# A change to a kernel

A Trainium2 kernel in raw Bass. Each change is traced through the code before it is run; then its result is given, and at the end why.

## The inputs

From the reference program:

~~~python
kernel_name = 'mk_xattn_seq_d2_seqx_r8_9a1179'
~~~

The reference program's inputs, by name, type and shape:

~~~text
x: float32 [4, 256, 256]
ctx_1024: float32 [4, 1601, 128]
mask_BxS2_bk0: bool [4, 1601]
L0_xattn_ln_q_g: float32 [256]
L0_xattn_ln_q_b: float32 [256]
L0_xattn_Wq: float32 [256, 1024]
L0_xattn_Wkv: float32 [128, 2048]
L0_xattn_Wo: float32 [1024, 256]
L0_xattn_attn_gate: float32 [1]
L0_xattn_ln_ff_g: float32 [256]
L0_xattn_ln_ff_b: float32 [256]
L0_xattn_W1: float32 [256, 1024]
L0_xattn_W2: float32 [1024, 256]
L0_xattn_ff_gate: float32 [1]
L1_xattn_W_mem: float32 [256, 128]
L1_xattn_W_gate: float32 [256, 512]
L1_xattn_b_gate: float32 [256]
L1_xattn_norm_w: float32 [256]
~~~

## The kernel

This version passes the check below. Parts that the changes do not touch are left out, as marked.

~~~python
import concourse.bass as bass
from concourse import mybir
from contextlib import ExitStack
import math
F32 = mybir.dt.float32
F32R = mybir.dt.float32r
U8 = mybir.dt.uint8
ACT = mybir.ActivationFunctionType
ALU = mybir.AluOpType
AX = mybir.AxisListType
P = 128
BIG = 2.0 ** 100
RECIPROCAL_PARTS = 4
PAIRS = 8
# ... lines 15 to 53 left out
def cross_attention_kernel(nc, x, media, media_mask, ln_q_g, ln_q_b, Wq, Wkv, Wo, attn_gate,
                           ln_ff_g, ln_ff_b, W1, W2, ff_gate, W_mem, W_gate, b_gate, norm_w, out):
    BATCH, TOK, DIM = x.shape
    KEYS, MED = media.shape[1:]
# ... lines 58 to 60 left out
    QT = TOK // P
    DT = DIM // P
    FT = FF // P
    KT = -(-KEYS // P)
    TAIL = KEYS - (KT - 1) * P
    GROUPS = -(-KT // 2)
    KPAD = KEYS + KEYS % 2
# ... lines 68 to 124 left out
    media_full = media[:, 0:(KT - 1) * P, :].rearrange("b (t p) e -> b p t e", p=P)
    media_tail = media[:, (KT - 1) * P:KEYS, :]
    LANES = 2
    assert BATCH % LANES == 0
    with ExitStack() as ctx:
# ... lines 130 to 149 left out
        nat0 = sb("nat0", [P, KT, MED])
# ... lines 151 to 168 left out
        v = ph("v", [P, 2, KT, 2 * P])
        ring = ph("ring", [P, GROUPS, 2, 2, TOK])
# ... lines 171 to 178 left out
        wo = ph("wo", [P, PAIRS, DIM])
# ... lines 180 to 186 left out
        def spread(offset, name, shape, n, dt=F32):
            size = (4 * math.prod(shape[1:]) + 31) // 32 * 32
            return [at(offset + i * size, f"{name}{i}", shape, dt) for i in range(n)]
        KB = 1024
        MT_SIZE = 4 * KPAD + 24
        MT_AT = 16 * KB + 2 * MT_SIZE
        assert starts["mt"] == MT_AT
        w2, w2_lo = at(0, "w2", [P, FT, DIM]), at(0, "w2_lo", [P, FT, DIM], F32R)
        w2_hi = at(8 * KB, "w2_hi", [P, FT, DIM], F32R)
        nat1 = at(16 * KB, "nat1", [P, KT, MED])
        raw_wg = at(16 * KB + 4 * KT * MED, "raw_wg", [P, DT, 2 * DIM])
        wm = at(20 * KB + 4 * KT * MED, "wm", [P, DT, MED])
        bgate = at(21 * KB + 4 * KT * MED, "bgate", [P, DIM])
        w1, w1_lo = at(MT_AT, "w1", [P, DT, FF]), at(MT_AT, "w1_lo", [P, DT, FF], F32R)
# ... lines 201 to 207 stand in the diff
        ZT_AT = [DEAD_UNREAD, DEAD_UNREAD + 2 * KB, DEAD_V + 10 * KB, DEAD_K + 34 * KB]
        zts = [at(spot, f"t_zt{i}", [P, DT, TOK]) for i, spot in enumerate(ZT_AT)]
# ... lines 210 to 215 stand in the diff
        mts_lo = spread(DEAD_RING + LANES * MT_SIZE, "t_mt_lo", [MED, KPAD], LANES, F32R)
        free = DEAD_RING + 2 * LANES * MT_SIZE
        gms_hi, gms_lo = spread(free, "t_gm_hi", [MED, TOK], LANES, F32R), spread(free + 2 * KB, "t_gm_lo", [MED, TOK], LANES, F32R)
        cxs, gxs, gate_s, fuseds, squares, ress = (
# ... lines 220 to 228 stand in the diff
        psum = ctx.enter_context(nc.psum_tensor("psum", [P, 4096], F32))
        score_set = [psum[:, 1024 * i:1024 * (i + 1)] for i in range(2)]
        aux = [psum[:, 512 * i:512 * (i + 1)] for i in range(4, 8)]
        aux_pair = [psum[:, 1024 * i:1024 * (i + 1)].rearrange("p (h n) -> p h n", h=2) for i in (2, 3)]
        lane_psum = [psum[:, 2048 * lane:2048 * (lane + 1)] for lane in range(LANES)]
        lane_bank = [[lane_psum[lane][:, 512 * i:512 * (i + 1)] for i in range(4)] for lane in range(LANES)]
        assert BANK["A", 6] == 0 and BANK["A", 7] == BANK["R", 7] == 3 and BANK["O", 0] == 2
        turn_psum = [score_set[1][:, 0:512], score_set[1][:, 512:1024], aux[0], aux[1]]
        gate_psum, wctx_psum = score_set[0], aux[0]
        first_hidden = psum[:, 2560:3584]
        ff2_psum = [aux[2], aux[3], aux[2], aux[3]]
# ... lines 240 to 246 stand in the diff
               "o_full": 1,
               "k_hi": NCH * PAIRS, "v_in": GROUPS * PAIRS // 2, "q_hi": PAIRS // 2, "zt_in": 1, "nm_in": PAIRS,
               "p_ready": GROUPS * PAIRS, "od_in": PAIRS, "mt_hi": NCH, "part_in": TUNITS,
               "k_lo": NCH * PAIRS, "m_max": SCORE_STEPS * PAIRS, "m4_ready": PAIRS, "negl_ready": PAIRS,
               "q_lo": PAIRS // 2, "mt_in": TUNITS, "rec_ready": RECIPROCAL_PARTS * PAIRS, "ot_ready": PAIRS,
               "x1_ready": 1, "mt_mixed": NCH, "mt_lo": NCH, "inv_ready": 1, "qs_ready": 1, "var_ready": 1, "z_ready": 1,
               "maskrow_ready": 2, "attention_step": 6, "mask_summed": 1,
# ... lines 254 to 260 stand in the diff
        S.update({(n, lane): sem(f"s_{n}_{lane}") for n in LANE_NAMES for lane in range(LANES)})
        S.update({(n, part): sem(f"s_{n}_{part}") for n in ("wk_in", "wv_in", "wq_in") for part in range(2)})
        TAIL_STEPS = 3 * LANES
        ROUNDS = BATCH // LANES
        def need(eng, name, it, per, k):
            if it * per + k > 0:
                eng.wait_ge(S[name], it * per + k)
        def upto(eng, name, b, k):
            if b * PER[name] + k > 0:
                eng.wait_ge(S[name], b * PER[name] + k)
        def emptied(eng, b, item):
# ... lines 272 to 274 left out
            elif kind == "V":
                upto(eng, "v_in", b, n * GROUPS + item[2] + 1)
# ... lines 277 to 290 left out
        def split_mm(dst, parts):
            for n, (a, m) in enumerate(parts):
                mm = nc.tensor.matmul(dst, a, m, start=(n == 0), stop=(n == len(parts) - 1))
# ... lines 294 to 302 left out
        def _(sp):
            sp.dma_start(mask8[:, 0, :], media_mask[0:1, :].broadcast_to([P, KEYS])).then_inc(S["mask0_in"], 16)
            sp.dma_start(nat0[:, 0:2 * TURN, :], media_full[0, :, 0:2 * TURN, :]).then_inc(S["media0_in"], 16)
            sp.dma_start(nat0[:, 2 * TURN:KT - 1, :], media_full[0, :, 2 * TURN:KT - 1, :]).then_inc(S["media_in"], 16)
            sp.dma_start(nat0[0:TAIL, KT - 1, :], media_tail[0, :, :]).then_inc(S["media_in"], 16)
            wq_v = Wq.rearrange("(t p) n -> p t n", p=P)
            for part, w in enumerate((slice(0, NEAR), slice(NEAR, INNER))):
                sp.dma_start(raw_kv[:, w], Wkv[:, w]).then_inc(S["wk_in", part], 16)
                sp.dma_start(wq[:, :, w], wq_v[:, :, w]).then_inc(S["wq_in", part], 16)
                sp.dma_start(raw_kv[:, INNER:2 * INNER][:, w], Wkv[:, INNER:2 * INNER][:, w]).then_inc(S["wv_in", part], 16)
            sp.dma_start(wo[:, :, :], Wo.rearrange("(t p) n -> p t n", p=P)).then_inc(S["weights_in"], 16)
            for i in range(1, BATCH):
                sp.dma_start(xs[:, i, :, :], x_v[i, :, :, :]).then_inc(S["x_in"], 16)
                sp.dma_start(mask8[:, i, :], media_mask[i:i + 1, :].broadcast_to([P, KEYS])).then_inc(S["x_in"], 16)
# ... lines 317 to 319 left out
            ):
                sp.dma_start(dst, src).then_inc(S["weights_in"], 16)
            for b in range(BATCH - 1):
                upto(sp, "t_full", b, TUNITS)
                sp.dma_start(nat0[:, 0:KT - 1, :], media_full[b + 1, :, :, :]).then_inc(S["media_in"], 16)
                sp.dma_start(nat0[0:TAIL, KT - 1, :], media_tail[b + 1, :, :]).then_inc(S["media_in"], 16)
            upto(sp, "mt_lo", BATCH - 1, NCH)
            upto(sp, "g_full", BATCH - 1, PAIRS // 2)
            sp.dma_start(w1[:, :, :], W1.rearrange("(t p) n -> p t n", p=P)).then_inc(S["w1_in"], 16)
            upto(sp, "k_full", BATCH - 1, PAIRS * NCH)
            upto(sp, "v_full", BATCH - 1, PAIRS // 2 * GROUPS)
            for dst, src in (
                (raw_wg[:, :, :], W_gate.rearrange("(t p) n -> p t n", p=P)),
                (wm[:, :, :], W_mem.rearrange("(t p) n -> p t n", p=P)),
                (bgate[:, :], b_gate.rearrange("(a n) -> a n", a=1).broadcast_to([P, DIM])),
            ):
                sp.dma_start(dst, src).then_inc(S["gate_weights_in"], 16)
            sp.dma_start(w2[:, :, :], W2.rearrange("(t p) n -> p t n", p=P)).then_inc(S["w2_in"], 16)
            sp.dma_start(normw[:, :], norm_w.rearrange("(a n) -> a n", a=1).broadcast_to([P, DIM]))\
                .then_inc(S["late_weights_in"], 16)
            def store(it):
                for lane in range(LANES):
                    for t in range(QT):
# ... lines 343 to 358 stand in the diff
        def _(pool):
            nc.gpsimd.memset(ident[:, :], 0.0).then_inc(S["identity"], 1)
            pool.wait_ge(S["identity"], 1)
# ... lines 362 to 367 left out
            def rms_root(it, lane, t):
                need(pool, ("ssq_ready", lane), it, QT, t + 1)
# ... lines 370 to 381 left out
            def sums(b, next_batch):
                for j in range(PAIRS):
                    n0, a0 = j * GROUPS, j * (GROUPS - 2)
                    upto(pool, "p_ready", b, n0 + 2)
                    upto(pool, "ad_full", b, j)
                    nc.gpsimd.tensor_tensor(acc[:, :, :, :], ring[:, 0, :, :, :], ring[:, 1, :, :, :], ALU.add)\
                        .then_inc(S["acc_done"], 1)
                    for g in range(2, GROUPS - 1):
# ... lines 390 to 421 left out
            for it in range(ROUNDS):
# ... lines 423 to 426 left out
        def _(act):
            def turned_in(i):
                act.wait_ge(S["ff_turned"], i + 1)
                for t in range(DT):
                    last = nc.scalar.activation(zts[i][:, t, :], turn_psum[i][:, t * TOK:(t + 1) * TOK],
                                                ACT.Identity, scale=norms[:, 2, t:t + 1], bias=norms[:, 3, t:t + 1])
                last.then_inc(S["ff_zfull"], 1)
            def gelu(i, half):
                act.wait_ge(S["ff_hidden"], 2 * i + half + 1)
                if half == 0 and i >= LANES:
                    act.wait_ge(S["ff_out"], i - LANES + 1)
                nc.scalar.activation(gts[i % LANES][:, 4 * half:4 * half + 4, :],
                                     hidden_psum(i, half).rearrange("p (c q) -> p c q", c=4), ACT.Gelu)\
                    .then_inc(S["ff_gelu"], 1)
            def x2_turned(i):
                act.wait_ge(S["x2t_psum"], i + 1)
                nc.scalar.copy(zts[i][:, :, :], x2t_bank[i].rearrange("p (t q) -> p t q", t=DT))\
# ... lines 444 to 448 left out
            def tanh(it, lane, tiles=range(QT)):
                for t in tiles:
                    need(act, ("ctx_ready", lane), it, QT, t + 1)
                    nc.scalar.activation(gate_s[lane][:, t, :], gate_s[lane][:, t, :],
# ... lines 453 to 463 stand in the diff
                    nc.scalar.copy(pts[lane][0:r, 2 * u:2 * u + w, :],
                                   lane_bank[lane][u % 4][0:r, 0:w * TOK].rearrange("p (t q) -> p t q", t=w))\
                        .then_inc(S["pt_act", lane], 1)
            def u_in(it, lane, tiles=(0, 1)):
                c0, c1 = tiles[0] * P, (tiles[-1] + 1) * P
                need(act, ("u_psum", lane), it, QT, tiles[-1] + 1)
                nc.scalar.copy(uts[lane][:, c0:c1], lane_bank[lane][3][:, c0:c1]).then_inc(S["u_ready", lane], len(tiles))
            def finish(it, lane, tiles=range(QT)):
                for t in tiles:
                    need(act, ("fused_ready", lane), it, QT, t + 1)
                    nc.scalar.activation(squares[lane][:, t, :], fuseds[lane][:, t, :], ACT.Square,
# ... lines 475 to 482 stand in the diff
                    .then_inc(S["norms_in"], 16)
            def attention(b, order):
                if order is FIRST:
                    act.wait_ge(S["norms_psum"], 1)
                    nc.scalar.copy(norms[:, :, :], score_set[0][:, 0:4 * DT].rearrange("p (a t) -> p a t", a=4))\
                        .then_inc(S["norms_ready"], 1)
                    act.wait_ge(S["norms_ready"], 1)
                for item in order:
                    kind, n = item[0], item[1]
                    if kind in USES_BANK:
                        bank = aux[bank_of(order, item)]
                    if kind == "B":
# ... lines 495 to 497 left out
                        nc.scalar.activation(unread[:, :], mask8[:, b + 1, :], ACT.Copy, accum_out=msum[:, 0:1])\
                            .then_inc(S["mask_summed"], 1)
                    elif kind == "P":
                        c0, c1 = REAL_CHUNKS[item[2]]
                        upto(act, "mt_mixed", b, NCH * n + item[2] + 1)
                        nc.scalar.copy(mt_hi[:, c0:c1], mt[:, c0:c1]).then_inc(S["mt_hi"], 1)
                    elif kind == "c":
                        c0, c1 = turned(item[2])
                        upto(act, "mt_in", b, n * TUNITS + item[2] + 1)
                        nc.scalar.activation(unread[:, c0:c1], mt[:, c0:c1], ACT.Copy,
                                             accum_out=part[:, item[2]:item[2] + 1]).then_inc(S["part_in"], 1)
                    elif kind == "I":
# ... lines 510 to 512 left out
                        nc.scalar.activation(maskrow[r, 0:KEYS], inv8[r, :], ACT.Copy, scale=-BIG)\
# ... lines 514 to 526 left out
                    elif kind == "K":
                        c0, c1 = CHUNKS[item[2]]
                        upto(act, "k_full", b, n * NCH + item[2] + 1)
                        nc.scalar.copy(k_hi[:, n % 2, c0:c1], bank[:, 0:c1 - c0]).then_inc(S["k_hi"], 1)
# ... lines 531 to 538 left out
                    elif kind == "R":
                        upto(act, "r_full", b, n + 1)
                        nc.scalar.copy(nm[:, :], bank[:, 0:TOK]).then_inc(S["nm_in"], 1)
                    elif kind == "D":
                        upto(act, "ad_full", b, n + 1)
                        upto(act, "ot_ready", b, n)
                        nc.scalar.copy(od[:, :], aux[bank_of(order, ("A", n))]).then_inc(S["od_in"], 1)
                    elif kind == "S":
                        g = item[2]
                        m = n * GROUPS + g
# ... lines 549 to 551 left out
                        if g < GROUPS - 1:
                            nc.scalar.activation(ring[:, g, :, :, :],
                                                 score_set[m % 2].rearrange("p (h i q) -> p h i q", h=2, i=2),
                                                 ACT.Exp).then_inc(S["p_ready"], 1)
                        else:
                            nc.scalar.activation(ring[0:TAIL, g, :, 0, :],
                                                 score_set[m % 2].rearrange("p (h i q) -> p h i q", h=2, i=2)
                                                 [0:TAIL, :, 0, :], ACT.Exp).then_inc(S["p_ready"], 1)
                    elif kind == "z":
                        turned_in(n)
                    elif kind == "w":
                        act.wait_ge(S["wg_psum"], 1)
                        nc.scalar.copy(wg[:, :, :], gate_psum.rearrange("p (f n) -> p f n", f=2 * DT))\
# ... lines 565 to 575 left out
            turned_in(3)
            x2_turned(0)
            gelu(3, 0)
            memory_hi(0)
# ... lines 580 to 605 stand in the diff
            tanh(last, 0)
            tanh(last, 1, (0,))
            finish(last, 0)
            u_in(last, 1, (1,))
            finish(last, 1, (0,))
            tanh(last, 1, (1,))
            finish(last, 1, (1,))
        @block.vector
        def _(dve):
# ... lines 615 to 619 left out
            nc.vector.memset(mt_hi[:, KEYS:KPAD].bitcast(F32), 0.0)
            nc.vector.memset(mt_lo[:, KEYS:KPAD].bitcast(F32), 0.0).then_inc(S["consts"], 1)
# ... lines 622 to 624 left out
            def tail_step(instruction):
                steps[1] += 1
                instruction.then_inc(S["tail_step"], 1)
                dve.wait_ge(S["tail_step"], steps[1])
            def statistics(i):
                for t in range(QT):
                    last = nc.vector.bn_stats(stat[:, i, t, :], xs[:, i, t, :])
                tail_step(last)
# ... lines 633 to 635 left out
                tail_step(last)
                nc.vector.tensor_scalar(var[:, i, :], mv[:, i, :, 1], LN_EPS, None, ALU.add).then_inc(S["ff_var"], 1)
            def normalised(i):
                dve.wait_ge(S["ff_rstd"], 2 if i == BATCH - 1 else 1)
                for t in range(QT):
                    last = nc.vector.tensor_scalar(zs[i][:, t, :], xs[:, i, t, :], mv[:, i, t, 0:1],
                                                   rstd[:, i, t:t + 1], ALU.subtract, ALU.mult)
                last.then_inc(S["ff_z"], 1)
            def split_tokens(i):
                dve.wait_ge(S["ff_zfull"], i + 1)
                tail_step(nc.vector.tensor_copy(zts_hi[i][:, :, :], zts[i][:, :, :]))
                nc.vector.tensor_tensor(zts_lo[i][:, :, :], zts[i][:, :, :], zts_hi[i][:, :, :].bitcast(F32),
                                        ALU.subtract).then_inc(S["ff_zt"], 1)
            def split_gelu(i, half):
                lane, f = i % LANES, slice(4 * half, 4 * half + 4)
                dve.wait_ge(S["ff_gelu"], 2 * i + half + 1)
                tail_step(nc.vector.tensor_copy(gts_hi[lane][:, f, :], gts[lane][:, f, :]))
                nc.vector.tensor_tensor(gts_lo[lane][:, f, :], gts[lane][:, f, :], gts_hi[lane][:, f, :].bitcast(F32),
                                        ALU.subtract).then_inc(S["ff_gsplit"], 1)
            def ff_sum(i):
                dve.wait_ge(S["ff_out"], i + 1)
                for t in range(QT):
                    last = nc.vector.scalar_tensor_tensor(xs[:, i, t, :], ff2_psum[i][:, t * DIM:(t + 1) * DIM],
                                                          gates[:, 1:2], xs[:, i, t, :], ALU.mult, ALU.add)
                last.then_inc(S["x2_ready"], 1)
            def memory_lo(i):
                dve.wait_ge(S["gm_hi_ready"], i + 1)
                nc.vector.scalar_tensor_tensor(gms_lo[i % LANES][:, :], gm_bank[i][:, 0:TOK], L1_SCALE,
                                               gms_hi[i % LANES][:, :].bitcast(F32), ALU.mult, ALU.subtract)\
# ... lines 665 to 683 stand in the diff
                        .then_inc(S["pt_dve", lane], 1)
            def context(it, lane, tiles=range(QT)):
                need(dve, ("gx_ready", lane), it, 1, 1)
# ... lines 687 to 701 stand in the diff
                    .then_inc(S["gx_ready", lane], 1)
# ... lines 703 to 708 stand in the diff
                                                   xs[:, it * LANES + lane, t, :], ALU.mult, ALU.add)\
                        .then_inc(S["fused_ready", lane], 1)
            def mean_square(it, lane, tiles=range(QT)):
                for t in tiles:
                    need(dve, ("square_ready", lane), it, QT, t + 1)
                    nc.vector.tensor_scalar(var[:, lane, t:t + 1], l1sum[lane][:, t:t + 1], 1.0 / DIM, RMS_EPS,
                                            ALU.mult, ALU.add).then_inc(S["ssq_ready", lane], 1)
            def result(it, lane, tiles=range(QT)):
                need(dve, ("out_stored", lane), it, 16 * QT, 0)
                for t in tiles:
                    need(dve, ("rms_ready", lane), it, QT, t + 1)
                    nc.vector.scalar_tensor_tensor(ress[lane][:, t, :], fuseds[lane][:, t, :],
                                                   rstd[:, lane, t:t + 1], normw[:, :],
                                                   ALU.mult, ALU.mult).then_inc(S["out_ready", lane], 1)
            def attention(b, order):
# ... lines 724 to 728 left out
                for item in order:
                    kind, n = item[0], item[1]
                    if kind in USES_BANK:
                        bank = aux[bank_of(order, item)]
                    if kind == "X":
# ... lines 734 to 740 left out
                        nc.vector.tensor_scalar(var[:, 0, :], mv[:, 0, :, 1], LN_EPS, None, ALU.add)\
# ... lines 742 to 758 left out
                    elif kind == "T":
                        c0, c1 = turned(item[2])
                        upto(dve, "t_full", b, n * TUNITS + item[2] + 1)
                        nc.vector.scalar_tensor_tensor(mt[:, c0:c1], mask8[:, b + 1, c0:c1], msum[:, 1:2],
                                                       bank[:, 0:c1 - c0], ALU.max, ALU.mult).then_inc(S["mt_in"], 1)
# ... lines 764 to 768 left out
                    elif kind == "Y":
                        c0, c1 = REAL_CHUNKS[item[2]]
                        nc.vector.scalar_tensor_tensor(mt[:, c0:c1], inv8[:, c0:c1], msum[:, 5:6], mt[:, c0:c1],
                                                       ALU.mult, ALU.add).then_inc(S["mt_mixed"], 1)
# ... lines 773 to 777 left out
                    elif kind == "Q":
                        upto(dve, "q_hi", b, n + 1)
                        bank = aux[bank_of(order, ("G", n))]
                        m = 2 * n % PAIRS
                        nc.vector.scalar_tensor_tensor(q_lo[:, m:m + 2, :], bank.rearrange("p (a q) -> p a q", a=2),
                                                       qs[:, 0:1], q_hi[:, m:m + 2, :].bitcast(F32),
                                                       ALU.mult, ALU.subtract).then_inc(S["q_lo"], 1)
# ... lines 785 to 800 left out
                    elif kind == "N":
# ... lines 802 to 807 left out
                        nc.vector.tensor_scalar(negl[:, :, :, 0:HD // 2],
                                                m4[:, :, :].unsqueeze(3).broadcast_to([P, QT, 2, HD // 2]),
                                                -1.0, None, ALU.mult).then_inc(S["negl_ready"], 1)
                    elif kind == "U":
# ... lines 812 to 816 left out
                        nc.vector.tensor_tensor(acc[0:TAIL, :, 0, :], acc[0:TAIL, :, 0, :],
                                                ring[0:TAIL, GROUPS - 1, :, 0, :], ALU.add).then_inc(S["acc_ready"], 1)
# ... lines 819 to 855 left out
            for lane in range(LANES):
                nc.vector.memset(mts_hi[lane][:, KEYS:KPAD].bitcast(F32), 0.0)
                nc.vector.memset(mts_lo[lane][:, KEYS:KPAD].bitcast(F32), 0.0).then_inc(S["pad_ready", lane], 1)
            normalised(BATCH - 1)
            ff_sum(0)
# ... lines 861 to 865 left out
            ff_sum(1)
            split_gelu(3, 0)
            memory_lo(0)
# ... lines 869 to 889 stand in the diff
                    for lane in range(LANES):
# ... lines 891 to 903 stand in the diff
            fuse(last, 0)
            fuse(last, 1, (0,))
            mean_square(last, 0)
            result(last, 0, (0,))
            context(last, 1, (1,))
# ... lines 909 to 915 left out
        def _(pe):
            mm = nc.tensor.matmul
# ... lines 918 to 925 left out
            def turn_z(i):
                pe.wait_ge(S["ff_z"], i + 1)
                if i < 2:
                    upto(pe, "p_ready", BATCH - 1, (PAIRS - 1) * GROUPS - 1)
# ... lines 930 to 942 left out
            def hidden(i, half):
# ... lines 944 to 950 left out
                else:
                    pe.wait_ge(S["ff_gelu"], 2 * (i - 1) + half + 1)
# ... lines 953 to 959 left out
            def ff_out(i):
# ... lines 961 to 966 left out
                for t in range(QT):
                    q = slice(t * P, (t + 1) * P)
                    for f in range(FT):
                        if t == 0 and f % 4 == 0:
                            pe.wait_ge(S["ff_gsplit"], 2 * i + f // 4 + 1)
                        for n, (g, w) in enumerate(((hi, w2_hi), (hi, w2_lo), (lo, w2_hi))):
                            last = mm(ff2_psum[i][:, t * DIM:(t + 1) * DIM], g[:, f, q], w[:, f, :],
                                      start=(f == 0 and n == 0), stop=(f == FT - 1 and n == 2))
                last.then_inc(S["ff_out"], 1)
            def turn_x2(i):
                pe.wait_ge(S["x2_ready"], i + 1)
                if i == 0:
                    pe.wait_ge(S["wctx_ready"], 1)
                elif i == 1:
                    pe.wait_ge(S["x2t_ready"], 1)
                transpose_tokens(x2t_bank[i], xs[:, i, :, :]).then_inc(S["x2t_psum"], 1)
            def turned_memory(i):
# ... lines 984 to 986 left out
                elif i == 1:
                    pe.wait_ge(S["gm_lo_ready"], 1)
                for t in range(DT):
                    last = mm(gm_bank[i][:, 0:TOK], wm[:, t, :], zts[i][:, t, :], start=(t == 0), stop=(t == DT - 1))
                last.then_inc(S["gm_psum"], 1)
            def turn_media(it, lane, t0, t1):
# ... lines 993 to 1022 stand in the diff
                                   (("pt_act", lane), it, GROUPS // 2 + 1)), w // 2 + 1)
                    for i, t in enumerate(range(2 * u, min(2 * u + 2, KT))):
                        r = rows_of(t)
                        for q in range(QT):
                            c0 = i * TOK + q * P
# ... lines 1028 to 1038 stand in the diff
                pe.wait_ge(S["wg_ready"], 1)
                pe.wait_ge(S["ff_zfull"], 3)
                for t in range(DT):
                    nc.tensor.transpose(wctx_psum[:, t * P:(t + 1) * P], wm[:, t, :], ident[:, :])
                for t in range(DT):
                    last = mm(wctx_psum[:, DIM:2 * DIM], wm[:, t, :], wg[:, DT + t, :], start=(t == 0), stop=(t == DT - 1))
                last.then_inc(S["wctx_psum"], 1)
            def context(it, lane, tiles=range(QT)):
                for q in tiles:
                    need(pe, ("u_ready", lane), it, QT, q + 1 if len(tiles) == 1 else QT)
                    mm(lane_bank[lane][2 + q], uts[lane][:, q * P:(q + 1) * P], wctx[:, :], start=True, stop=True)\
                        .then_inc(S["ctx_psum", lane], 1)
            def gate_of_tokens(it, lane):
                for q in range(QT):
                    for t in range(DT):
                        last = mm(lane_bank[lane][1][:, q * DIM:(q + 1) * DIM],
                                  zts[it * LANES + lane][:, t, q * P:(q + 1) * P], wg[:, t, :],
                                  start=(t == 0), stop=(t == DT - 1))
                last.then_inc(S["gx_psum", lane], 1)
            def attention(b, order):
# ... lines 1059 to 1063 left out
                for item in order:
                    kind, n = item[0], item[1]
                    if kind in USES_BANK:
                        bank = aux[bank_of(order, item)]
# ... lines 1068 to 1078 left out
                    elif kind == "W":
                        upto(pe, "z_ready", b, n + 1)
                        transpose_tokens(bank, z).then_inc(S["w_full"], 1)
# ... lines 1082 to 1179 left out
                    elif kind == "D":
                        upto(pe, "acc_ready", b, n + 1)
                        bank = aux[bank_of(order, ("A", n))]
# ... lines 1183 to 1185 left out
                        last.then_inc(S["ad_full"], 1)
# ... lines 1187 to 1211 left out
            turn_x2(0)
# ... lines 1213 to 1215 left out
            turn_x2(1)
# ... lines 1217 to 1220 left out
            turn_media(0, 0, 0, KT)
            pe.wait_ge(S["x2t_ready"], 2)
            pe.wait_ge(S["gm_lo_ready"], 2)
            turn_media(0, 1, 0, 8)
            ff_out(3)
            pe.wait_ge(S["x2_ready"], 3)
            turn_media(0, 1, 8, KT - 1)
            for it in range(ROUNDS):
                scores(it, 0, 0)
# ... lines 1230 to 1271 stand in the diff
def kernel(**inputs):
    import numpy as _np
    import concourse.bacc as _bacc
    from concourse import mybir as _mybir
# ... lines 1276 to 1287 left out
~~~

## The check

Each version is built for the chip and then run in the instruction-level simulator with its race detector on. The run must end, and the outputs must be finite and agree with the reference within bounds. A version can fail by a data race, a semaphore race, a deadlock, NaN or inf, wrong values, a read of memory that it has not written, or a refusal by the build. The simulator fills memory that was never written with NaN and refuses most reads of bytes that still belong to an earlier tile.

## Change 1, to the kernel above

~~~diff
--- before.py
+++ after.py
@@ -201,7 +201,6 @@
         w1_hi = at(MT_AT + 8 * KB, "w1_hi", [P, DT, FF], F32R)
         normw = at(MT_AT + 16 * KB, "normw", [P, DIM])
         wctx = at(MT_AT + 17 * KB, "wctx", [MED, 2 * DIM])
-        nats = [nat0, nat1]
         DEAD_Z, DEAD_UNREAD, DEAD_V, DEAD_K, DEAD_RING = [starts[t] for t in ("z", "unread", "v", "k_hi", "ring")]
         zs = spread(DEAD_Z, "t_z", [P, QT, DIM], 2) + [at(DEAD_UNREAD + 4 * KB, "t_z2", [P, QT, DIM])]
         zs.append(at(DEAD_K + 32 * KB, "t_z3", [P, QT, DIM]))
@@ -210,6 +209,7 @@
         zts_lo = [at(spot, f"t_zt_lo{i}", [P, DT, TOK], F32R) for i, spot in enumerate(ZT_AT)]
         zts_hi = spread(DEAD_V, "t_zt_hi", [P, DT, TOK], 3, F32R) + [at(DEAD_K + 36 * KB, "t_zt_hi3", [P, DT, TOK], F32R)]
         wg = at(DEAD_V + 6 * KB, "wg", [P, 2 * DT, DIM])
+        nats = [nat0, nat1] + spread(DEAD_V + 12 * KB, "nat2", [P, KT, MED], LANES)
         gts, gts_lo = spread(DEAD_K, "t_gelu", [P, FT, TOK], LANES), spread(DEAD_K, "t_gelu_lo", [P, FT, TOK], LANES, F32R)
         gts_hi = spread(DEAD_K + 16 * KB, "t_gelu_hi", [P, FT, TOK], LANES, F32R)
         mts_hi = spread(DEAD_RING, "t_mt_hi", [MED, KPAD], LANES, F32R)
@@ -220,9 +220,9 @@
             spread(free + 4 * KB * (i + 1), name, [P, QT, DIM], LANES)
             for i, name in enumerate(("t_cx", "t_gx", "t_gate", "t_fused", "t_square", "t_res")))
         uts = spread(free + 28 * KB, "t_u", [MED, TOK], LANES)
-        l1top, l1max, l1den, l1rec, l1sum = (
+        l1top, l1max, l1den0, l1den1, l1rec, l1sum = (
             spread(free + 30 * KB + 64 * i, name, [P, QT], LANES)
-            for i, name in enumerate(("t_top", "t_max", "t_den", "t_rec", "t_sum")))
+            for i, name in enumerate(("t_top", "t_max", "t_den", "t_den_far", "t_rec", "t_sum")))
         p1s = [at(0, "t_p10", [P, QT, KPAD]), at(MT_AT, "t_p11", [P, QT, KPAD])]
         pts = spread(DEAD_K, "t_pt", [P, KT, TOK], LANES)
         ctx.enter_context(phase)
@@ -240,7 +240,10 @@
         x2t_bank = [aux[0], aux[0], lane_bank[0][0], lane_bank[1][0]]
         gm_bank = [aux[1], aux[1], lane_bank[0][0], lane_bank[1][0]]
         PIECES = [(0, 1024), (1024, 1536), (1536, KEYS)]
-        MEDIA_ORDER = [[(0, 0), (0, 1), (0, 2), (1, 0), (1, 1), (1, 2)], [(0, 0), (1, 0), (0, 1), (0, 2), (1, 1), (1, 2)]]
+        MEDIA_AT = [(0, 1024, 1536), (512, 512, 0)]
+        NEAR_TILES = 8
+        HALVES = ((0, NEAR_TILES * P), (NEAR_TILES * P, KEYS))
+        PT_ORDER = [(lane, u) for groups in (range(4), range(4, GROUPS)) for lane in range(LANES) for u in groups]
         PER = {"media_in": 32,
                "t_full": TUNITS, "w_full": 1, "g_full": PAIRS // 2, "k_full": NCH * PAIRS, "v_full": GROUPS * PAIRS // 2,
                "m_full": 2 * SCORE_STEPS * PAIRS, "r_full": PAIRS, "s_full": 2 * GROUPS * PAIRS, "ad_full": PAIRS,
@@ -254,7 +257,7 @@
                "acc_done": (GROUPS - 2) * PAIRS, "acc_folded": PAIRS, "acc_ready": PAIRS, "rstd_ready": 1}
         NAMES = list(PER) + """norms_in norms_psum norms_ready weights_in consts identity kv_hi kv_split
             w1_in w2_in ff_w_hi ff_w_split ff_zfull ff_gsplit gates_ready gate_weights_in wg_psum wg_ready wctx_psum wctx_ready late_weights_in ff_var ff_rstd ff_z ff_turned ff_zt ff_hidden ff_gelu ff_out x2_ready x2t_psum x2t_ready gm_psum gm_hi_ready gm_lo_ready x0_in x_in mask0_in media0_in tail_step""".split()
-        LANE_NAMES = """media_in media_t_psum media_hi media_lo pad_ready
+        LANE_NAMES = """cx_ready media_in media_t_psum media_hi media_lo pad_ready
             l1_scores l1_max l1_exp pt_psum pt_act pt_dve u_psum u_ready gx_psum gx_ready ctx_psum ctx_ready
             gate_ready fused_ready square_ready ssq_ready rms_ready out_ready out_stored""".split()
         S = {n: sem("s_" + n) for n in NAMES}
@@ -343,16 +346,13 @@
                         need(sp, ("out_ready", lane), it, QT, t + 1)
                         sp.dma_start(out_v[it * LANES + lane, :, t, :], ress[lane][:, t, :])\
                             .then_inc(S["out_stored", lane], 16)
+            for i in range(BATCH):
+                if i == LANES:
+                    upto(sp, "ad_full", BATCH - 1, PAIRS)
+                sp.dma_start(nats[i][:, 0:KT - 1, :], media_full[i, :, :, :]).then_inc(S["media_in", i % LANES], 16)
+                sp.dma_start(nats[i][0:TAIL, KT - 1, :], media_tail[i, :, :]).then_inc(S["media_in", i % LANES], 16)
             for it in range(ROUNDS):
-                for lane in range(LANES):
-                    need(sp, ("u_psum", lane), it, QT, 0)
-                    sp.dma_start(nats[lane][:, 0:KT - 1, :], media_full[it * LANES + lane, :, :, :])\
-                        .then_inc(S["media_in", lane], 16)
-                    sp.dma_start(nats[lane][0:TAIL, KT - 1, :], media_tail[it * LANES + lane, :, :])\
-                        .then_inc(S["media_in", lane], 16)
-                if it:
-                    store(it - 1)
-            store(ROUNDS - 1)
+                store(it)
             for lane in range(LANES):
                 sp.wait_ge(S["out_stored", lane], 16 * QT * ROUNDS)
         @block.gpsimd
@@ -453,11 +453,14 @@
                                          ACT.Tanh, scale=0.5).then_inc(S["gate_ready", lane], 1)
             def softmax(it, lane, t):
                 need(act, ("l1_max", lane), it, QT, t + 1)
-                nc.scalar.activation(p1s[lane][:, t, 0:KEYS], lane_psum[lane][:, 0:KEYS], ACT.Exp,
-                                     bias=l1max[lane][:, t:t + 1],
-                                     accum_out=l1den[lane][:, t:t + 1]).then_inc(S["l1_exp", lane], 1)
-            def probabilities_in(it, lane):
-                for u in range(0, GROUPS, 2):
+                for (c0, c1), den in ((HALVES[0], l1den0), (HALVES[1], l1den1)):
+                    nc.scalar.activation(p1s[lane][:, t, c0:c1], lane_psum[lane][:, c0:c1], ACT.Exp,
+                                         bias=l1max[lane][:, t:t + 1],
+                                         accum_out=den[lane][:, t:t + 1]).then_inc(S["l1_exp", lane], 1)
+            def probabilities_in(it):
+                for lane, u in PT_ORDER:
+                    if u % 2:
+                        continue
                     need(act, ("pt_psum", lane), it, GROUPS, u + 1)
                     r = rows_of(2 * u)
                     w = 2 if 2 * u + 1 < KT else 1
@@ -475,8 +478,9 @@
                                          accum_out=l1sum[lane][:, t:t + 1]).then_inc(S["square_ready", lane], 1)
             def media_hi(it, lane, piece):
                 c0, c1 = PIECES[piece]
+                at0 = MEDIA_AT[it][piece]
                 need(act, ("media_t_psum", lane), it, len(PIECES), piece + 1)
-                nc.scalar.copy(mts_hi[lane][:, c0:c1], lane_psum[lane][:, c0:c1]).then_inc(S["media_hi", lane], 1)
+                nc.scalar.copy(mts_hi[lane][:, c0:c1], lane_psum[lane][:, at0:at0 + c1 - c0]).then_inc(S["media_hi", lane], 1)
             act.dma_start(xs[:, 0, :, :], x_v[0, :, :, :]).then_inc(S["x0_in"], 16)
             for i, row in enumerate((ln_q_g, ln_q_b, ln_ff_g, ln_ff_b)):
                 act.dma_start(normrows[i * DT:(i + 1) * DT, :], row.rearrange("(t p) -> t p", p=P))\
@@ -580,26 +584,31 @@
             x2_turned(1)
             gelu(3, 1)
             memory_hi(1)
+            for lane in range(LANES):
+                for piece in range(len(PIECES)):
+                    media_hi(0, lane, piece)
             for it in range(ROUNDS):
-                if it:
-                    for lane in range(LANES):
-                        tanh(it - 1, lane)
-                for lane, piece in MEDIA_ORDER[it]:
-                    media_hi(it, lane, piece)
                 for t in range(QT):
                     for lane in range(LANES):
                         softmax(it, lane, t)
-                for lane in range(LANES):
-                    probabilities_in(it, lane)
+                probabilities_in(it)
                 for lane in range(LANES):
                     if it:
                         finish(it - 1, lane)
                 if it < ROUNDS - 1:
                     for lane in range(LANES):
                         x2_turned(LANES * (it + 1) + lane)
-                        u_in(it, lane)
+                        media_hi(it + 1, lane, 0)
+                    u_in(it, 0)
                     for lane in range(LANES):
                         memory_hi(LANES * (it + 1) + lane)
+                    tanh(it, 0)
+                    media_hi(it + 1, 0, 1)
+                    media_hi(it + 1, 0, 2)
+                    u_in(it, 1)
+                    media_hi(it + 1, 1, 1)
+                    media_hi(it + 1, 1, 2)
+                    tanh(it, 1)
             last = ROUNDS - 1
             u_in(last, 0)
             u_in(last, 1, (0,))
@@ -665,19 +674,22 @@
                     .then_inc(S["gm_lo_ready"], 1)
             def media_lo(it, lane, piece):
                 c0, c1 = PIECES[piece]
+                at0 = MEDIA_AT[it][piece]
                 need(dve, ("media_hi", lane), it, len(PIECES), piece + 1)
-                nc.vector.tensor_tensor(mts_lo[lane][:, c0:c1], lane_psum[lane][:, c0:c1],
+                nc.vector.tensor_tensor(mts_lo[lane][:, c0:c1], lane_psum[lane][:, at0:at0 + c1 - c0],
                                         mts_hi[lane][:, c0:c1].bitcast(F32), ALU.subtract)\
                     .then_inc(S["media_lo", lane], 1)
             def maximum(it, lane, t):
-                for half, (c0, c1) in enumerate(((0, 1024), (1024, KEYS))):
+                for half, (c0, c1) in enumerate(HALVES):
                     need(dve, ("l1_scores", lane), it, 2 * QT, 2 * t + half + 1)
                     last = nc.vector.reduce_max(l1top[lane][:, half:half + 1], lane_psum[lane][:, c0:c1], axis=AX.X)
                 tail_step(last)
                 nc.vector.tensor_scalar(l1max[lane][:, t:t + 1], l1top[lane][:, 0:1], l1top[lane][:, 1:2], -1.0,
                                         ALU.max, ALU.mult).then_inc(S["l1_max", lane], 1)
-            def probabilities_in(it, lane):
-                for u in range(1, GROUPS, 2):
+            def probabilities_in(it):
+                for lane, u in PT_ORDER:
+                    if u % 2 == 0:
+                        continue
                     need(dve, ("pt_psum", lane), it, GROUPS, u + 1)
                     nc.vector.tensor_copy(pts[lane][:, 2 * u:2 * u + 2, :],
                                           lane_bank[lane][u % 4].rearrange("p (t q) -> p t q", t=2))\
@@ -687,15 +699,19 @@
                 for t in tiles:
                     need(dve, ("ctx_psum", lane), it, QT, t + 1)
                     bank = lane_bank[lane][2 + t]
-                    nc.vector.tensor_scalar(cxs[lane][:, t, :], bank[:, 0:DIM], l1rec[lane][:, t:t + 1], None, ALU.mult)
                     nc.vector.scalar_tensor_tensor(gate_s[lane][:, t, :], bank[:, DIM:2 * DIM], l1rec[lane][:, t:t + 1],
                                                    gxs[lane][:, t, :], ALU.mult, ALU.add)\
                         .then_inc(S["ctx_ready", lane], 1)
+                    nc.vector.tensor_scalar(cxs[lane][:, t, :], bank[:, 0:DIM], l1rec[lane][:, t:t + 1], None, ALU.mult)\
+                        .then_inc(S["cx_ready", lane], 1)
+            def denominators(it):
+                for lane in range(LANES):
+                    need(dve, ("l1_exp", lane), it, 2 * QT, 2 * QT)
+                    tail_step(nc.vector.tensor_tensor(l1den0[lane][:, :], l1den0[lane][:, :], l1den1[lane][:, :], ALU.add))
+                    tail_step(nc.vector.reciprocal(l1rec[lane][:, :], l1den0[lane][:, :]))
             def gate_of_tokens(it, lane):
                 if it == 0 and lane == 0:
                     dve.wait_ge(S["gate_weights_in"], 16 * 3)
-                need(dve, ("l1_exp", lane), it, QT, QT)
-                tail_step(nc.vector.reciprocal(l1rec[lane][:, :], l1den[lane][:, :]))
                 need(dve, ("gx_psum", lane), it, 1, 1)
                 nc.vector.tensor_tensor(gxs[lane][:, :, :], lane_bank[lane][1].rearrange("p (t d) -> p t d", t=QT),
                                         bgate[:, :].unsqueeze(1).broadcast_to([P, QT, DIM]), ALU.add)\
@@ -703,6 +719,7 @@
             def fuse(it, lane, tiles=range(QT)):
                 for t in tiles:
                     need(dve, ("gate_ready", lane), it, QT, t + 1)
+                    need(dve, ("cx_ready", lane), it, QT, t + 1)
                     tail_step(nc.vector.scalar_tensor_tensor(fuseds[lane][:, t, :], gate_s[lane][:, t, :], 1.0,
                                                              cxs[lane][:, t, :], ALU.add, ALU.mult))
                     nc.vector.scalar_tensor_tensor(fuseds[lane][:, t, :], fuseds[lane][:, t, :], 0.5,
@@ -869,21 +886,34 @@
             split_gelu(3, 1)
             memory_lo(1)
             ff_sum(2)
+            for piece in range(len(PIECES)):
+                media_lo(0, 0, piece)
+            media_lo(0, 1, 0)
+            ff_sum(3)
+            media_lo(0, 1, 1)
             for it in range(ROUNDS):
-                for lane, piece in MEDIA_ORDER[it]:
-                    if it or (lane, piece) != (1, 2):
-                        media_lo(it, lane, piece)
-                    if it == 0 and (lane, piece) == (1, 0):
-                        ff_sum(3)
                 maximum(it, 0, 0)
                 if it == 0:
-                    media_lo(it, 1, 2)
+                    media_lo(0, 1, 2)
                 maximum(it, 1, 0)
                 maximum(it, 0, 1)
                 maximum(it, 1, 1)
-                for lane in range(LANES):
-                    probabilities_in(it, lane)
-                if it:
+                probabilities_in(it)
+                denominators(it)
+                if it < ROUNDS - 1:
+                    for lane in range(LANES):
+                        media_lo(it + 1, lane, 0)
+                    for lane in range(LANES):
+                        memory_lo(LANES * (it + 1) + lane)
+                    for lane in range(LANES):
+                        gate_of_tokens(it, lane)
+                    context(it, 0)
+                    media_lo(it + 1, 0, 1)
+                    media_lo(it + 1, 0, 2)
+                    media_lo(it + 1, 1, 1)
+                    media_lo(it + 1, 1, 2)
+                    context(it, 1)
+                else:
                     dve.wait_ge(S["late_weights_in"], 16)
                     for lane in range(LANES):
                         fuse(it - 1, lane)
@@ -891,13 +921,8 @@
                         mean_square(it - 1, lane)
                     for lane in range(LANES):
                         result(it - 1, lane)
-                for lane in range(LANES):
-                    if it < ROUNDS - 1:
-                        memory_lo(LANES * (it + 1) + lane)
-                    gate_of_tokens(it, lane)
-                if it < ROUNDS - 1:
                     for lane in range(LANES):
-                        context(it, lane)
+                        gate_of_tokens(it, lane)
             last = ROUNDS - 1
             context(last, 0)
             context(last, 1, (0,))
@@ -993,30 +1018,33 @@
                 need(pe, ("media_in", lane), it, 32, 32)
                 for t in range(t0, t1):
                     r = rows_of(t)
-                    last = nc.tensor.transpose(lane_psum[lane][:, t * P:t * P + r], nats[lane][0:r, t, :],
+                    piece = 0 if t < NEAR_TILES else 1 if t < KT - 1 else 2
+                    c0 = MEDIA_AT[it][piece] + t * P - PIECES[piece][0]
+                    last = nc.tensor.transpose(lane_psum[lane][:, c0:c0 + r], nats[it * LANES + lane][0:r, t, :],
                                                ident[0:r, 0:r])
-                    if t in (7, 11, KT - 1):
+                    if t in (NEAR_TILES - 1, KT - 2, KT - 1):
                         last.then_inc(S["media_t_psum", lane], 1)
             def scores(it, lane, t):
                 if t == 0:
                     pe.wait_ge(S["gm_lo_ready"], it * LANES + lane + 1)
                     pe.wait_ge(S["pad_ready", lane], 1)
-                else:
-                    need(pe, ("l1_exp", lane), it, QT, t)
                 q = slice(t * P, (t + 1) * P)
                 hi, lo = mts_hi[lane], mts_lo[lane]
                 for n, c0 in enumerate(range(0, KPAD, 512)):
                     c1 = min(c0 + 512, KPAD)
                     if t == 0 and n != 1:
-                        need(pe, ("media_lo", lane), it, len(PIECES), max(n, 1))
+                        need(pe, ("media_lo", lane), it, len(PIECES), len(PIECES) if it else max(n, 1))
+                    if t == 1 and n in (0, 2):
+                        need(pe, ("l1_exp", lane), it, 2 * QT, 1 + n // 2)
                     last = split_mm(lane_psum[lane][:, c0:c1], [(gms_hi[lane][:, q], hi[:, c0:c1]),
                                                                 (gms_hi[lane][:, q], lo[:, c0:c1]),
                                                                 (gms_lo[lane][:, q], hi[:, c0:c1])])
                     if c1 in (1024, KPAD):
                         last.then_inc(S["l1_scores", lane], 1)
-            def turn_probabilities(it, lane):
-                need(pe, ("l1_exp", lane), it, QT, QT)
-                for u in range(GROUPS):
+            def turn_probabilities(it):
+                for lane, u in PT_ORDER:
+                    if u in (0, 2):
+                        need(pe, ("l1_exp", lane), it, 2 * QT, 2 * QT if u else 2 * QT - 1)
                     if u >= 4:
                         w = u - 4
                         need(pe, *((("pt_dve", lane), it, GROUPS // 2) if w % 2 else
@@ -1028,11 +1056,14 @@
                             last = nc.tensor.transpose(lane_bank[lane][u % 4][0:r, c0:c0 + P],
                                                        p1s[lane][:, q, t * P:t * P + r], ident[:, :])
                     last.then_inc(S["pt_psum", lane], 1)
+            def probabilities_turned(it, lane):
+                need(pe, ("pt_act", lane), it, GROUPS // 2 + 1, GROUPS // 2 + 1)
+                need(pe, ("pt_dve", lane), it, GROUPS // 2, GROUPS // 2)
             def weighted_media(it, lane, parts=((0, TOK),)):
                 for c0, c1 in parts:
                     for t in range(KT):
                         r = rows_of(t)
-                        last = mm(lane_bank[lane][3][:, c0:c1], nats[lane][0:r, t, :], pts[lane][0:r, t, c0:c1],
+                        last = mm(lane_bank[lane][3][:, c0:c1], nats[it * LANES + lane][0:r, t, :], pts[lane][0:r, t, c0:c1],
                                   start=(t == 0), stop=(t == KT - 1))
                     last.then_inc(S["u_psum", lane], (c1 - c0) // P)
             def combine_weights():
@@ -1230,42 +1261,45 @@
                 if it == 0:
                     pe.wait_ge(S["x2_ready"], BATCH)
                     turn_media(0, 1, KT - 1, KT)
+                else:
+                    for name in ("ctx_ready", "cx_ready"):
+                        need(pe, (name, 1), it - 1, QT, QT)
                 scores(it, 1, 0)
                 scores(it, 0, 1)
                 scores(it, 1, 1)
-                for lane in range(LANES):
-                    turn_probabilities(it, lane)
-                if it == ROUNDS - 1:
-                    for lane in range(LANES):
-                        need(pe, ("pt_dve", lane), it, GROUPS // 2, GROUPS // 2)
-                        gate_of_tokens(it, lane)
-                for lane in range(LANES):
-                    need(pe, ("pt_act", lane), it, GROUPS // 2 + 1, GROUPS // 2 + 1)
-                    need(pe, ("pt_dve", lane), it, GROUPS // 2, GROUPS // 2)
-                    if it < ROUNDS - 1:
-                        turn_x2(LANES * (it + 1) + lane)
-                        weighted_media(it, lane)
+                turn_probabilities(it)
                 if it < ROUNDS - 1:
                     for lane in range(LANES):
+                        probabilities_turned(it, lane)
+                        turn_x2(LANES * (it + 1) + lane)
+                        turn_media(it + 1, lane, 0, NEAR_TILES)
+                    weighted_media(it, 0)
+                    for lane in range(LANES):
                         turned_memory(LANES * (it + 1) + lane)
+                    for lane in range(LANES):
+                        need(pe, ("media_lo", lane), it + 1, len(PIECES), 1)
                         gate_of_tokens(it, lane)
+                    context(it, 0)
+                    need(pe, ("gx_ready", 0), it, 1, 1)
+                    pe.wait_ge(S["gm_lo_ready"], LANES * (it + 1) + 1)
+                    turn_media(it + 1, 0, NEAR_TILES, KT)
+                    weighted_media(it, 1)
+                    need(pe, ("gx_ready", 1), it, 1, 1)
+                    pe.wait_ge(S["gm_lo_ready"], LANES * (it + 1) + 2)
+                    turn_media(it + 1, 1, NEAR_TILES, KT)
+                    context(it, 1)
+                    for name in ("ctx_ready", "cx_ready"):
+                        need(pe, (name, 0), it, QT, QT)
+                else:
                     for lane in range(LANES):
-                        context(it, lane)
-                else:
+                        probabilities_turned(it, lane)
+                        gate_of_tokens(it, lane)
                     weighted_media(it, 0)
                     weighted_media(it, 1, ((0, P),))
                     context(it, 0)
                     context(it, 1, (0,))
                     weighted_media(it, 1, ((P, TOK),))
                     context(it, 1, (1,))
-                if it < ROUNDS - 1:
-                    for lane in range(LANES):
-                        pe.wait_ge(S["gm_lo_ready"], LANES * (it + 1) + lane + 1)
-                        need(pe, ("gx_ready", lane), it, 1, 1)
-                        turn_media(it + 1, lane, 0, 8)
-                    for lane in range(LANES):
-                        need(pe, ("ctx_ready", lane), it, QT, QT)
-                        turn_media(it + 1, lane, 8, KT)
 _INS = ['x', 'ctx_1024', 'mask_BxS2_bk0', 'L0_xattn_ln_q_g', 'L0_xattn_ln_q_b', 'L0_xattn_Wq', 'L0_xattn_Wkv',
         'L0_xattn_Wo', 'L0_xattn_attn_gate', 'L0_xattn_ln_ff_g', 'L0_xattn_ln_ff_b', 'L0_xattn_W1', 'L0_xattn_W2',
         'L0_xattn_ff_gate', 'L1_xattn_W_mem', 'L1_xattn_W_gate', 'L1_xattn_b_gate', 'L1_xattn_norm_w']
~~~

### Trace

**Step 1. The hunks in order.**
- `nats` moves and gains two buffers from `DEAD_V + 12 * KB`.
- `l1den` becomes `l1den0` and `l1den1`, one more 64-byte pair in the small area.
- `MEDIA_ORDER` goes. `MEDIA_AT`, `NEAR_TILES`, `HALVES` and `PT_ORDER` arrive. `cx_ready` joins the lane semaphores.
- SP: all four media loads are issued up front on `("media_in", i % LANES)`, then the stores.
- ACT: exp in two halves, `l1_exp` now four per lane and round; `media_hi` reads PSUM at `MEDIA_AT`; loops reordered.
- DVE: the same offsets and order, `denominators`, `cx_ready` increments and a wait in `fuse`.
- PE: `turn_media` offsets and buffers, finer `l1_exp` waits, a new round order.

**Step 2. Sizes.** `t in (7, 11, KT - 1)` becoming `(NEAR_TILES - 1, KT - 2, KT - 1)` fits KT = 13, hence GROUPS = 7. `raw_wg` spans 4 KB, `wm` 1 KB and `bgate` 1 KB, so DIM = 256, DT = 2, MED = 128. TOK = 256, QT = 2. Four entries in `ff2_psum` and `ZT_AT` give BATCH = 4 and ROUNDS = 2.

**Step 3. Do the new buffers collide inside v?** One buffer is 13*128*4 = 6656 bytes, a multiple of 32. Two occupy 12288 to 25600 past `DEAD_V`. `v` has 2*13*256*4 = 26624 bytes. `zts_hi` takes 0 to 6 KB, `wg` 6 to 10 KB, `zts[2]` 10 to 12 KB, so nothing printed overlaps. The DMA waits `upto(sp, "ad_full", BATCH - 1, PAIRS)`. The D arm accumulates in the A bank and PE matmuls complete in order, so the reads of `v` should be over; the exact A/D placement is left out.

**Step 4. Exp halves.** Can PE overwrite scores before exp reads them? At t == 1, `need(pe, ("l1_exp", lane), it, 2 * QT, 1 + n // 2)` asks for 1 at n = 0 (banks 0, 1, columns below 1024) and 2 at n = 2 (banks 2, 3). In round 1 these are 5 and 6. The exp halves read exactly those banks, so the counts match. In `turn_probabilities`, u = 0 asks for 3: both near halves are written, and u = 0, 1 read columns 0 to 511 and write banks 0, 1. u = 2 asks for 4. Closed by those waits.

**Step 5. PT_ORDER.** The order is lane 0 u 0..3, lane 1 u 0..3, lane 0 u 4..6, lane 1 u 4..6. ACT takes even u, DVE odd u, in that order. u = 4 waits `pt_act` 1, u = 5 waits `pt_dve` 1, u = 6 waits `pt_act` 2. Each earlier bank is then evacuated. Totals of 4 and 3 per lane match `GROUPS // 2 + 1` and `GROUPS // 2`.

**Step 6. PSUM layout of round 1 media.** Piece 0 at 512 uses banks 1 and 2, piece 1 bank 1, piece 2 bank 0. `probabilities_turned` empties all banks first. `turn_x2` takes bank 0 and `weighted_media` bank 3. `gate_of_tokens` writes bank 1 after `media_lo` reaches 3 + 1 = 4, so banks 1 and 2 have been read. Context writes bank 2, also behind that wait, and bank 3 behind `u_ready`. Piece 1 into bank 1 follows `gx_ready`; piece 2 into bank 0 follows `gm_lo_ready` 3 or 4. Next scores wait `media_lo` 6 and both `ctx_ready` and `cx_ready`, for lane 0 at the end of round 0 and lane 1 at the top of round 1. The banks are ordered.

**Step 7. Can round 0 block itself?** PE: x2 turns, near media, weighted 0, memory 2 and 3, gates, context 0, far media 0, weighted 1, far media 1, context 1. ACT: `x2_turned`, near `media_hi`, `u_in(0, 0)`, `memory_hi` twice, `tanh(0, 0)`, far `media_hi` 0, `u_in(0, 1)`, far `media_hi` 1, `tanh(0, 1)`. DVE: near `media_lo`, `memory_lo`, gates, context 0, far `media_lo` 0 and 1, context 1. `tanh(0, 0)` needs DVE context 0, which needs PE context 0, which needs `u_in(0, 0)`, earlier on ACT. DVE context 1 needs `u_in(0, 1)`, which needs weighted 1; that depends only on earlier steps. No cycle appears.

**Step 8. New names.** `l1den0` and `l1den1` are written through `accum_out` for both t before `denominators` waits for all four `l1_exp` counts. `tail_step` waits between the add, in place, and the reciprocal. `cxs` now signals `cx_ready`, which `fuse` awaits with k = t + 1. The round 1 overwrite of `l1den0` comes behind `l1_max` of round 1, later on DVE than the reciprocal. Sound.

**Step 9. The media semaphore.** The removed SP block held `need(sp, ("u_psum", lane), it, QT, 0)`: in round 1 it made SP wait for u_psum 2, after PE had consumed round 0 media, before issuing the next increments to the same semaphore. Now the loop runs:
- i = 0: two DMAs to `nats[0]`, +16 each on `("media_in", 0)`.
- i = 1: the same on lane 1.
- i = 2: SP waits for `ad_full`, then two DMAs to `nats[2]`, again on `("media_in", 0)`.
- i = 3: likewise on lane 1.

PE waits `need(pe, ("media_in", lane), it, 32, 32)`: 32 in round 0 and 64 in round 1.

Does anything make i = 0 land, or the PE wait pass, before i = 2 is issued? SP waits on no `media_in`. `ad_full` comes from the attention phase, whose producers never consume these reloads. PE's `turn_media(0, 0, 0, KT)` comes after that phase, so its wait at 32 may run after SP has issued i = 2. Four DMAs can then be counting toward one wait of 32.

**Step 10. Does queue order rescue it?** The Trainium skill's DMA page says completion is not FIFO per issuing engine, and that with two DMAs in flight sharing one semaphore the wait can pass before the earlier one has landed, because the later one's early engine increments fill the count. Here the tail load of i = 0 could stand at 15 while i = 2 supplies the missing one. PE would then transpose `nats[0]` too early. Lane 1 has the same shape with i = 1 and i = 3. The printed code elsewhere keeps partial waits apart: `wk_in` and `wq_in` per part, `media0_in` apart from `media_in`, and `upto(sp, "t_full", b, TUNITS)` before each reload. This site lost its counterpart.

**Step 11. Weighing.** Allocation, banks, counts and progress come out sound where printed. The one fault found is the `media_in` wait at 32 that the increments for media 2 or 3 can help meet, with no ordering between them and that wait. It lies on the dependency graph whatever the timing, so the detector should report it even though the values would probably come out right. The unordered read of `nats[0]` or `nats[1]` is its consequence and ranks second. The remaining doubt is whether the detector takes DMAs of one queue as ordered. The forecast is a semaphore race.

Verdict before the run: it fails with a semaphore race (chance of passing: 27 in 100).

### Result

The version failed with a semaphore race.

~~~text
SemaphoreRace: PE (I-11965) waits for semaphore $184 s_media_in_0 >= 32, which can be met by SP (I-90) (incremented it to 16), SP (I-91) (incremented it to 32) and also by SP (I-95) (incremented it to 48), SP (I-96) (incremented it to 64): on hardware the wait may pass after either.
~~~

## Trying a fix

Step 9 found this: PE's wait for `s_media_in_0` >= 32 counts SP I-90 and I-91, yet I-95 and I-96, the i = 2 loads, can help meet it. SP must see 32 on each lane's semaphore before i = 2; lane 1 has the same slip.

~~~diff
--- before.py
+++ after.py
@@ -350,4 +350,6 @@
                 if i == LANES:
                     upto(sp, "ad_full", BATCH - 1, PAIRS)
+                    for lane in range(LANES):
+                        need(sp, ("media_in", lane), 0, 32, 32)
                 sp.dma_start(nats[i][:, 0:KT - 1, :], media_full[i, :, :, :]).then_inc(S["media_in", i % LANES], 16)
                 sp.dma_start(nats[i][0:TAIL, KT - 1, :], media_tail[i, :, :]).then_inc(S["media_in", i % LANES], 16)
~~~

The i = 2 and i = 3 increments now come after both lanes' first 32, so they are ordered after the increments that PE's wait counts. SP waits only on loads it has already issued, so no cycle is added, and four buffers with early loads stay. The wait for 64 counts every increment. The remaining risk is a second race in the reordered rounds, or in left-out lines, hidden by this one; steps 4 to 8 make it modest. Chance of passing: 84 in 100.

The patched version passed the check.

The pass confirms that the added SP waits order the increments of i = 2 and i = 3 after those that PE counts to 32, and it shows no second fault; the patched version was not run on a chip. This cures the fault. It gives up only the overlap of the second pair of loads with the first. "SP must see 32 on each lane's semaphore before i = 2" is too strong: lane 1's 32 is needed only before i = 3.

## Why change 1 failed

The Trainium skill's DMA page gives the rule: DMAs can complete out of issue order, and with several in flight on one semaphore, later engine increments can fill an earlier count. A chip could therefore let PE transpose `nats[0]` before all of it has landed (not run). Before the change, `need(sp, ("u_psum", lane), it, QT, 0)` held the second pair back until PE had used the first.

The trace in hindsight. Step 9 decided it, with step 10 giving the rule. Step 10's tail load standing at 15 with one increment from i = 2 is a valid case: 16 + 15 + 1 = 32. Sizes in step 2 are inferred, and step 3 left the A/D placement open because those lines are left out. The result settles that the detector does not take the increments of DMAs issued from SP as ordered by issue alone. The early read of `nats[0]` or `nats[1]` follows from the shared count, and the patched version closes it too. That version keeps the buffers, banks and loop order, so steps 3 to 8 met no objection in the simulator.

To carry over. When a change issues DMA loads earlier, check whether the removed wait kept a later load's increments off a semaphore whose smaller count is still awaited; if so, and the consumer keeps its wait for that smaller count, the issuing engine must wait, before it issues the next set, until the earlier set has landed or until something ordered after the consumer's wait has happened, as the removed `u_psum` wait did; or each set in flight needs its own semaphore.
